# A change to a kernel

A Trainium2 kernel in raw Bass. Each change is traced through the code before it is run; then its result is given, and at the end why.

## The inputs

The reference program's inputs, by name, type and shape:

~~~text
x: float32 [8, 512, 256]
ctx_1024: float32 [8, 512, 256]
L0_attn_Wk: float32 [128, 256]
L0_attn_bk: float32 [128]
L0_attn_Wv: float32 [128, 256]
L0_attn_bv: float32 [128]
L0_attn_Wq: float32 [128, 256]
L0_attn_bq: float32 [128]
L0_attn_Wo: float32 [256, 128]
L0_attn_bo: float32 [256]
L0_xattn_w_q: float32 [256, 256]
L0_xattn_b_q: float32 [256]
L0_xattn_w_k: float32 [256, 256]
L0_xattn_b_k: float32 [256]
L0_xattn_w_v: float32 [256, 256]
L0_xattn_b_v: float32 [256]
L0_xattn_w_o: float32 [256, 256]
L0_xattn_b_o: float32 [256]
L0_ffn_W_qkv: float32 [256, 768]
L0_ffn_b_qkv: float32 [768]
L0_ffn_W_gate: float32 [256, 8]
L0_ffn_b_gate: float32 [8]
L0_ffn_W_experts: float32 [8, 256, 256]
L0_ffn_b_experts: float32 [8, 256]
~~~

## The kernel

This version passes the check below. Parts that the changes do not touch are left out, as marked.

~~~python
from contextlib import ExitStack
import concourse.bass as bass
from concourse import mybir
F32 = mybir.dt.float32
I32 = mybir.dt.int32
F32R = mybir.dt.float32r
ALU = mybir.AluOpType
ACT = mybir.ActivationFunctionType
AX_X = mybir.AxisListType.X
P = 128
B, T, D = 8, 512, 256
DC = D // P
TB = T // P
MEM = 128
H, HD = 16, 16
G, HG = 4, 4
E = 8
TERMS = 3
ROWS = TERMS * HD
VW = HD + 4
SHIFT = 2
SIDES = 2
PAIRS = H // SIDES
HALF = PAIRS // DC
RING = 3
Q_PART = (0, 0, 1)
K_PART = (0, 1, 0)
GATE_W = P // TB
EPS = 1e-5
DECAY, RATE = 0.99, 0.01
A_AT = [0, 512, 896, 1152]
PHASES = [("C", 0)] + [ph for n in range(B - 1) for ph in (("C", n + 1), ("S", n))] + [("S", B - 1)]
PHASE = {ph: p for p, ph in enumerate(PHASES)}
SLOTS = G * TB
MAX_LEAD = 6
GROUPS = G * len(PHASES)
LIN_FIRST = {"q1": (-23, 0), "k1": (-23, 1), "v1": (-22, 0), "s0": (-22, 1), "s1": (-21, 0), "s23": (-21, 1),
             "o1": (-20, 0), "y01": (-19, 0), "y23": (-19, 1), "kc0": (-18, 0), "cv0": (-18, 0), "x0": (-17, 1),
             "x1": (-16, 0), "qc0": (-15, 0), "cv1": (-15, 1), "kc1": (-14, 1), "qc1": (-13, 0),
             "stats01": (-19, 1), "stats23": (-18, 0), "aggr": (-18, 0), "root": (-18, 0), "apply01": (-18, 0),
             "apply23": (-18, 0),
             "x_bias": (-21, 0), "x1_bias": (-17, 0), "load_xT": (-21, 1), "load_x": (-12, 0), "load_ctx": (-12, 0)}
LIN_SECOND = {"q1": (-13, 1), "k1": (-12, 0), "v1": (-14, 0), "s0": (-6, 1), "s1": (-5, 1), "s23": (-4, 1),
              "o1": (-3, 1), "y01": (-1, 1), "y23": (0, 1), "kc0": (2, 1), "x0": (4, 0), "x1": (5, 0), "qc0": (6, 1),
              "cv0": (5, 1), "cv1": (7, 1), "kc1": (9, 1), "qc1": (10, 1),
              "stats01": (0, 0), "stats23": (1, 0), "aggr": (1, 0), "root": (1, 1), "apply01": (2, 0), "apply23": (2, 1),
              "x_bias": (-4, 0), "x1_bias": (24, 0), "load_xT": (-11, 0), "load_x": (3, 0), "load_ctx": (12, 0)}
LIN_THIRD = {"q1": (-37, 1), "k1": (-36, 1), "v1": (-35, 1), "s0": (-34, 0), "s1": (-33, 0), "s23": (-32, 0),
             "o1": (-31, 0), "y01": (-28, 0), "y23": (-25, 0), "x0": (-17, 0), "x1": (-16, 0), "x_bias": (-29, 0)}
LIN = {"q1": (-36, 1), "k1": (-33, 1), "v1": (-32, 1), "s0": (-27, 0), "s1": (-25, 0), "s23": (-24, 0),
# ... lines 51 to 55 left out
MID_LONG = {"hT0": (20, 0), "hT1": (20, 1), "cy0": (21, 1), "cy1": (22, 1), "x2T0": (27, 0), "x2T1": (28, 0),
            "gate": (29, 0), "gateT": (31, 0), "combT": (33, 1), "be0": (36, 0), "be1": (37, 0), "k3c0": (34, 0), "q3c0": (35, 1),
            "v3a": (38, 0), "v3b": (39, 1), "k3c1": (42, 0), "q3c1": (43, 1),
            "stats01": (22, 1), "stats23": (23, 1), "aggr": (24, 0), "root": (24, 1), "apply01": (25, 1),
            "apply23": (26, 0), "g_exp": (32, 0), "choose": (32, 1), "choose_end": (33, 0)}
MID_SHORT = {"hT0": (18, 0), "hT1": (18, 1), "cy0": (19, 0), "cy1": (19, 1), "x2T0": (21, 0), "x2T1": (21, 1),
             "k3c0": (22, 0), "q3c0": (22, 1), "gate": (23, 0), "gateT": (24, 0), "k3c1": (27, 1), "q3c1": (28, 1), "v3a": (29, 1),
             "v3b": (31, 1), "combT": (32, 0), "be0": (33, 0), "be1": (36, 0),
             "stats01": (20, 0), "stats23": (20, 0), "aggr": (20, 0), "root": (20, 1), "apply01": (21, 0),
             "apply23": (21, 0), "g_exp": (25, 0), "choose": (25, 1), "choose_end": (26, 0)}
LAST = {"sum": (3, 0), "stats01": (4, 0), "stats23": (4, 1), "aggr": (5, 0), "root": (5, 1), "apply01": (7, 0),
        "apply23": (8, 0), "out": (9, 0)}
MOE_LONG = [(33, 1), (35, 0)] + [(s, 1) for s in (36, 37, 40, 44, 45, 46, 47, 48, 49, 52)] + \
           [(53, 0), (55, 0), (56, 0), (57, 1)]
MOE_FIRST = [(26, 1), (27, 0), (28, 0), (29, 0), (30, 1), (31, 0), (32, 1), (33, 0), (33, 1), (36, 1), (37, 0),
             (38, 0), (39, 0), (40, 0), (41, 0), (41, 1)]
MOE_LAST_BUT_ONE = [(33, 1), (35, 0)] + [(s, 1) for s in (36, 37, 40, 41)] + [(43, 0), (44, 0)] + \
                   [(s, 1) for s in (44, 45, 46, 47, 48, 49)] + [(52, 0), (52, 1)]
MOE_LAST = [(26, 1), (28, 0), (30, 1)] + [(s, 1) for s in range(32, 45)]
MOE_ENTRIES = TB * E // 2 + 2
UNITS_LIN = ("q1", "k1", "v1", "s0", "s1", "s23", "o1", "y01", "y23", "x0", "x1", "kc0", "qc0", "cv0", "cv1", "kc1", "qc1")
UNITS_MID = ("hT0", "hT1", "cy0", "cy1", "x2T0", "x2T1", "k3c0", "q3c0", "gate", "gateT", "k3c1", "q3c1", "v3a", "v3b",
             "combT", "be0", "be1")
FIRST_HALF, LAST_HALF = 2 * -23, 2 * (SLOTS * len(PHASES) + 10)
def start_of(kind, n):
    return SLOTS * PHASE[kind, n]
def lin_table(n):
    return LIN_FIRST if n == 0 else LIN_SECOND if n == 1 else {**LIN, **LIN_THIRD} if n == 2 else LIN
def lin_at(task, n):
    slot, half = lin_table(n)[task]
    return 2 * (slot + (start_of("C", n) if n >= 2 else 0)) + half
def mid_at(task, n):
    slot, half = (MID_SHORT if n in (0, B - 1) else MID_LONG)[task]
    return 2 * (slot + start_of("C", n)) + half
def last_at(task, n):
    slot, half = LAST[task]
    return 2 * (slot + start_of("S", n) + SLOTS) + half
def moe_at(n, k):
    table = MOE_FIRST if n == 0 else MOE_LAST if n == B - 1 else MOE_LAST_BUT_ONE if n == B - 2 else MOE_LONG
    slot, half = table[k]
    return 2 * (slot + start_of("C", n)) + half
def heads_slot(g):
    return 4 * g + (5 if g in (G * PHASE["C", n] + G - 1 for n in (0, B - 1)) else 6)
def plan_units():
    halves = {t: [] for t in range(FIRST_HALF, LAST_HALF + 1)}
    for g in range(GROUPS):
        halves[2 * (4 * g - 2)].append(("shift", g))
    for n in range(B):
        for k in range(TB * E // 2):
            halves[moe_at(n, k)].append((f"moe{k}", n))
    for n in range(B):
        for task in UNITS_MID:
            halves[mid_at(task, n)].append((task, n))
    for n in range(B):
        for task in UNITS_LIN:
            halves[lin_at(task, n)].append((task, n))
    for g in range(GROUPS):
        halves[2 * heads_slot(g) + 1].append(("heads", g))
    assert max(len(units) for units in halves.values()) <= 2
    return halves
UNITS = plan_units()
ORDER = [unit for t in sorted(UNITS) for unit in UNITS[t]]
PLACE = {unit: u for u, unit in enumerate(ORDER)}
SPLITS = ("kc0", "kc1", "qc0", "qc1", "k3c0", "k3c1", "q3c0", "q3c1")
def own_signal(task):
    return task in SPLITS or task in ("be0", "be1", "shift", "heads", "gateT", "x2T0", "x2T1") or task.startswith("moe")
TAKEN = {unit: sum(not own_signal(ORDER[v][0]) for v in range(u % 2, u + 1, 2)) for u, unit in enumerate(ORDER)}
ENTRY = {}
for unit in ORDER:
    if unit[0].startswith("moe") or unit[0] in ("be0", "be1"):
        ENTRY[unit] = MOE_ENTRIES * unit[1] + sum(1 for other in ENTRY if other[1] == unit[1])
def plan_others():
    halves = {e: {t: [] for t in range(FIRST_HALF, LAST_HALF + 1)} for e in ("dve", "pool", "act", "sp")}
    for n in range(B):
# ... lines 130 to 132 left out
        for task in ("sum", "apply01", "apply23"):
            halves["pool" if n + 1 < B else "dve"][last_at(task, n)].append((task, 2, n))
        for task in ("apply01", "apply23"):
            halves["act"][lin_at(task, n)].append((task, 0, n))
            halves["act"][mid_at(task, n)].append((task, 1, n))
        for task in ("stats01", "stats23", "aggr"):
            halves["dve"][lin_at(task, n)].append((task, 0, n))
            halves["dve"][mid_at(task, n)].append((task, 1, n))
            halves["dve"][last_at(task, n)].append((task, 2, n))
        for task in ("choose", "choose_end"):
# ... lines 143 to 154 left out
    for (task, n), k in ENTRY.items():
# ... lines 156 to 161 left out
OTHERS = plan_others()
FIRST = ("wq1", "wk1", "bq1", "bk1")
EARLY = ("wv1", "bv1", "decay", "wo1", "bo1", "ident")
STAGED = ("we", "wqkv3")
def head_tile(i):
    g, n = i // (HG * TB), i % (HG * TB)
    return g, n // (TB * SIDES), n // SIDES % TB, n % SIDES
def decoder(nc, x, xT, ctxT, w, out):
    with ExitStack() as ctx:
        def sb(name, shape, dt=F32):
            return ctx.enter_context(nc.sbuf_tensor(name, shape, dt))
        def sem(name):
            return ctx.enter_context(nc.semaphore(name))
        W = {name: sb("w_" + name, list(ap.shape)) for name, ap in w.items() if name not in STAGED}
# ... lines 176 to 178 left out
        x_s = sb("x_s", [P, TB, D])
# ... lines 180 to 185 left out
        v1 = lin[:, 1280:1280 + TB * MEM].rearrange("p (n m) -> p n m", n=TB)
# ... lines 187 to 189 left out
        gateT = sb("gateT", [P, P])[:]
        x1 = sb("x1", [P, TB, D])
        x1b = sb("x1b", [P, TB, D])
        x2 = sb("x2", [P, 2, TB, D])
# ... lines 194 to 196 left out
        ks = sb("ks", [P, RING, HALF, T])
# ... lines 198 to 206 left out
        mv = sb("mv", [P, 3, TB, 2])
        var = sb("var", [P, 3, TB])
        rstd = sb("rstd", [P, 3, TB])
# ... lines 210 to 222 left out
        we_part = (sb("we_hi", [P, DC, E * D]), sb("we_lo", [P, DC, E * D]))
        w3_part = (sb("w3_hi", [P, DC, 3 * D]), sb("w3_lo", [P, DC, 3 * D]))
        w3_stage = (heads[:].rearrange("p n d -> p (n d)").rearrange("p (c d) -> p c d", c=DC),
                    moe[:, 0, :].rearrange("p (c d) -> p c d", c=DC))
        W3_COLS = (slice(0, 2 * D), slice(2 * D, 3 * D))
        we_stage = (probs[:].rearrange("p s h t -> p (s h t)")[:, 0:E * D],
                    x2[:].rearrange("p k n d -> p (k n d)"))
        sc = ctx.enter_context(nc.psum_tensor("sc", [P, SIDES, 512], F32))
        mx = ctx.enter_context(nc.psum_tensor("mx", [P, 3, 512], F32))
        ms = ctx.enter_context(nc.psum_tensor("ms", [P, 2, 512], F32))
        op = ctx.enter_context(nc.psum_tensor("op", [P, 512], F32))
        w_first, w_in, w_late, we_in = sem("w_first"), sem("w_in"), sem("w_late"), sem("we_in")
        scaled, we_cut, w3_in, w3_cut, fills = sem("scaled"), sem("we_cut"), sem("w3_in"), sem("w3_cut"), sem("fills")
        x_in, xT_in, ctx_in, y_out = sem("x_in"), sem("xT_in"), sem("ctx_in"), sem("y_out")
# ... lines 237 to 248 left out
        ln_out = [sem(f"ln_out{k}") for k in range(3)]
        zeros, xb_out, x1b_out, x2_high, x2_low = sem("zeros"), sem("xb_out"), sem("x1b_out"), sem("x2_high"), sem("x2_low")
        g_step, g_exp = sem("g_step"), sem("g_exp")
        moe_out, acc = sem("moe_out"), sem("acc")
        LN_STEPS = (12, 12, 10)
        G_STEPS = 12
        LATE = tuple(n for n in w if n not in FIRST + EARLY + STAGED)
        block = ctx.enter_context(nc.Block())
        def unit_bank(unit):
            return ms[:, PLACE[unit] % 2, :]
        def wait_unit(eng, *unit):
            eng.wait_ge(ms_t[PLACE[unit] % 2], PLACE[unit] // 2 + 1)
# ... lines 261 to 275 left out
        def half_stack(task, n):
            return 2 * PHASE["S" if "3" in task else "C", n] + int(task[-1])
        def stack_of(g):
            return 2 * (g // G) + g % G // 2
# ... lines 280 to 309 left out
            def shift(g):
                sp.wait_ge(shift_out, g + 1)
                wide = HG // SIDES
                first = wide * (g % 2)
                for side in range(SIDES):
                    at = 64 * side + ROWS
                    rows = SHIFT * wide * TB
                    sp.dma_start(qs[at:at + SHIFT, stack_of(g) % RING, first:first + wide, :]
                                 .rearrange("a h (n t) -> a (h n) t", n=TB),
                                 shift_r[rows * side:rows * side + rows, g % 2, :]).then_inc(shift_in[g % 2], 16)
            def output(n):
                if n + 1 < B:
                    sp.wait_ge(ln_out[2], TB * (n + 1))
                    sp.dma_start(out[n:n + 1].rearrange("o (n p) d -> p (o n) d", p=P), x2[:, n % 2, :, :]).then_inc(y_out, 16)
                else:
                    for h in range(2):
                        sp.wait_ge(ln_out[2], TB * n + 2 * h + 2)
                        sp.dma_start(out[n:n + 1, 2 * h * P:2 * h * P + 2 * P].rearrange("o (n p) d -> p (o n) d", p=P),
                                     x2[:, n % 2, 2 * h:2 * h + 2, :]).then_inc(y_out, 16)
# ... lines 329 to 353 left out
            def mm(dst, lhsT, rhs, first, last):
                return nc.tensor.matmul(dst, lhsT, rhs, start=first, stop=last, skip_group_check=True)
            def busy(times, wide):
                for _ in range(times):
                    mm(op[:, 0:wide], oT[:, 0:P], oT[:, 0:wide], True, True)
            def project(dst, wt, src, cols):
                for c in range(DC):
                    last = mm(dst, wt[:, c, cols], src[:, c, :], c == 0, c == DC - 1)
                return last
            def project_rows(bank, width, src, wt, cols, blocks):
                for j, t in enumerate(blocks):
                    for c in range(DC):
                        last = mm(bank[:, j * width:(j + 1) * width], src[:, c, t * P:(t + 1) * P], wt[:, c, cols],
                                  c == 0, c == DC - 1)
                return last
            def project_parts(dst, wt, src, cols):
                for m, (i, j) in enumerate(((0, 0), (1, 0), (0, 1))):
                    for c in range(DC):
                        last = mm(dst, wt[j][:, c, cols].bitcast(F32R), src[i][:, c, :].bitcast(F32R),
                                  m == 0 and c == 0, m == 2 and c == DC - 1)
                return last
            def project_part_rows(bank, width, src, wt, cols, blocks):
                for b, t in enumerate(blocks):
                    for m, (i, j) in enumerate(((0, 0), (1, 0), (0, 1))):
                        for c in range(DC):
                            last = mm(bank[:, b * width:(b + 1) * width], src[i][:, c, t * P:(t + 1) * P].bitcast(F32R),
                                      wt[j][:, c, cols].bitcast(F32R), m == 0 and c == 0, m == 2 and c == DC - 1)
                return last
            def gate_blocks(bank, src, wt):
                for i in range(2):
                    for c in range(DC):
                        for t in range(TB):
                            last = mm(bank[GATE_W * t:GATE_W * t + GATE_W, 0:P], wt[:, c, :], src[i][:, c, t * P:t * P + P],
                                      i == 0 and c == 0, i == 1 and c == DC - 1)
                return last
            def transpose_rows(bank, src, c):
                for t in range(TB):
                    last = nc.tensor.transpose(bank[:, t * P:(t + 1) * P], src[:, t, c * P:(c + 1) * P], ident[:])
                return last
# ... lines 393 to 498 left out
            def max_tiles(i):
                g, pair, t, _ = head_tile(i)
                e = stack_of(g)
                if i % 32 == 0:
                    for name in "kq":
                        pe.wait_ge(stack_in[name], 16 * TERMS * SIDES * (e + 1))
                if i >= 2:
                    pe.wait_ge(max_out, i - 1)
                for side in range(SIDES):
                    at = 64 * side
                    mm(mx[:, (i + side) % 3, :], qs[at:at + ROWS, e % RING, 2 * (g % 2) + pair, t * P:t * P + P].bitcast(F32R),
                       ks[at:at + ROWS, e % RING, 2 * (g % 2) + pair, :].bitcast(F32R), True, True).then_inc(max_t, 1)
# ... lines 511 to 523 left out
            def values(s):
                g, kb = s // TB, s % TB
                p = g // G
                pe.wait_ge(exp_out, 2 * s + 2)
                if s % SLOTS == 0:
                    layer, n = PHASES[p]
                    for name in ("cv0", "cv1") if layer == "C" else ("v3a", "v3b"):
                        wait_unit_out(pe, name, n)
                if kb == 0 and g >= 1:
                    pe.wait_ge(oT_out, g)
                for j in range(HG):
                    at = (HG * (g % G) + j) * VW
                    last = mm(op[32 * j:32 * j + 32, :], v2[p % 2][:, kb, at:at + 32],
                              probs[:, (2 * s + j // 2) % 3, j % 2, :], kb == 0, kb == TB - 1)
                last.then_inc(pv, 1)
# ... lines 539 to 564 left out
        def _(act):
            def copy(dst, src, bias=None):
                if bias is None:
                    return nc.scalar.activation(dst, src, ACT.Copy)
                return nc.scalar.activation(dst, src, ACT.Identity, bias=bias, scale=1.0)
            def high(task, n):
                name, c = task[0], int(task[-1])
                e = half_stack(task, n)
                bias = {"kc": W["bk2"], "qc": bq2, "k3": W["bk3"], "q3": bq3}[task[0:2]]
                if e >= 1:
                    act.wait_ge(stack_in[name], 16 * TERMS * SIDES * e)
                wait_unit(act, task, n)
                copy(part[name][:, 0, :].bitcast(F32R), unit_bank((task, n)), bias[:, c:c + 1]).then_inc(part_high[name], 1)
            def take_out(task, n):
                bank = unit_bank((task, n))
                done = ms_out[PLACE[task, n] % 2]
                if task in ("q1", "k1"):
                    if n >= 1:
                        wait_unit(act, "qc1", n - 1)
                    wait_unit(act, task, n)
                    copy(q1T if task == "q1" else k1T, bank, W["b" + task][:, 0:1]).then_inc(done, 1)
                elif task == "o1":
                    wait_unit(act, task, n)
                    copy(o1T[:], bank).then_inc(done, 1)
                elif task in ("x0", "x1"):
                    wait_unit(act, task, n)
                    copy(x1T[:, int(task[1]), :], bank).then_inc(done, 1)
                elif task in ("hT0", "hT1"):
                    wait_unit(act, task, n)
                    copy(headsT[:, int(task[2]), :], bank).then_inc(done, 1)
                elif task in ("x2T0", "x2T1"):
                    wait_unit(act, task, n)
                    copy(x2T_part[0][:, int(task[3]), :].bitcast(F32R), bank).then_inc(x2_high, 1)
                elif task == "gate":
                    wait_unit(act, task, n)
                    copy(gateT, bank[:, 0:P]).then_inc(done, 1)
                elif task == "combT":
                    wait_unit(act, task, n)
                    copy(combT, bank[0:E, :]).then_inc(done, 1)
                elif task in ("be0", "be1"):
                    k = ENTRY[task, n]
                    wait_unit(act, task, n)
                    if k >= 2:
                        act.wait_ge(acc, 2 * (k - 1))
                    copy(moe[:, k % 2, :], bank).then_inc(moe_out, 2)
                elif task.startswith("moe"):
                    k = ENTRY[task, n]
                    t, pair = int(task[3:]) // (E // 2), int(task[3:]) % (E // 2)
                    wait_unit(act, task, n)
                    act.wait_ge(g_step, G_STEPS * (n + 1))
                    if k >= 2:
                        act.wait_ge(acc, 2 * (k - 1))
                    for j in range(2):
                        e = 2 * pair + j
                        nc.scalar.activation(moe[:, k % 2, j * D:j * D + D], bank[:, j * D:j * D + D], ACT.Copy,
                                             scale=comb[:, t, e:e + 1]).then_inc(moe_out, 1)
            def exps(s, h):
                act.wait_ge(score, 2 * s + h + 1)
                if s - 1 + h >= 1:
                    act.wait_ge(pv, s - 1 + h)
                nc.scalar.activation(probs[:, (2 * s + h) % 3, :, :], sc[:], ACT.Exp).then_inc(exp_out, 1)
            def other(task, k, n):
                if task == "oT":
                    act.wait_ge(pv, TB * (k + 1))
                    if k >= 1:
                        wait_unit(act, "heads", k - 1)
                    copy(oT[:], op[:]).then_inc(oT_out, 1)
                elif task in ("apply01", "apply23"):
                    src, dst = ((x_s, x1), (x1b, x2[:, n % 2]))[k]
                    if k == 0 and n >= 1:
                        act.wait_ge(x1b_out, n)
                    if k == 1 and n == 0:
                        act.wait_ge(we_cut, 2 * DC)
                    if k == 1 and n >= 2:
                        act.wait_ge(y_out, 16 * (n - 1))
                    act.wait_ge(ln_step[k], LN_STEPS[k] * (n + 1))
                    for t in (0, 1) if task == "apply01" else (2, 3):
                        nc.scalar.activation(dst[:, t, :], src[:, t, :], ACT.Identity, bias=drop[:, k, t:t + 1],
                                             scale=rstd[:, k, t:t + 1]).then_inc(ln_out[k], 1)
                else:
                    act.wait_ge(g_step, G_STEPS * n + 3)
                    nc.scalar.activation(g_e[:], g_l[:], ACT.Exp).then_inc(g_exp, 1)
            for name in ("bq1", "bk1"):
                act.dma_start(W[name][:], w[name]).then_inc(w_first, 16)
            for name in EARLY:
                if name != "decay":
                    act.dma_start(W[name][:], w[name]).then_inc(w_in, 16)
            act.wait_ge(w_first, 16 * len(FIRST))
            for t in range(FIRST_HALF, LAST_HALF + 1):
                s, h = t // 2, t % 2
                if t == lin_at("y01", 0):
                    act.wait_ge(w_late, 16 * len(LATE))
                    nc.scalar.mul(bq2[:], W["bq2"][:], HD ** -0.5).then_inc(scaled, 1)
                    nc.scalar.mul(bq3[:], W["bq3"][:], HD ** -0.5).then_inc(scaled, 1)
                    nc.scalar.mul(W["wq2"][:], W["wq2"][:], HD ** -0.5).then_inc(scaled, 1)
                    act.wait_ge(w3_in, 16 * 2)
                    nc.scalar.mul(w3_stage[0][:, :, 0:D], w3_stage[0][:, :, 0:D], HD ** -0.5).then_inc(scaled, 1)
                    act.wait_ge(scaled, 4)
                if t == 2 * -12:
                    act.wait_ge(we_in, 16 * DC)
                    for c in range(DC):
                        copy(we_part[0][:, c, :].bitcast(F32R), we_stage[c]).then_inc(we_cut, 1)
                    for k in range(2):
                        copy(w3_part[0][:, :, W3_COLS[k]].bitcast(F32R), w3_stage[k]).then_inc(w3_cut, 1)
                if t == 0:
                    act.wait_ge(we_cut, 2 * DC)
                    act.wait_ge(w3_cut, 4)
                if 0 <= s < SLOTS * len(PHASES):
                    exps(s, h)
                for task, n in UNITS.get(t - 1, []):
# ... lines 675 to 678 left out
                for task, k, n in OTHERS["act"][t]:
                    other(task, k, n)
                if t == lin_at("qc0", 0) + 1:
                    act.wait_ge(fills, 5)
                    act.wait_ge(part_low["q"], 1)
                    for i in range(TERMS):
                        act.dma_start(qs[64 + HD * i:64 + HD * i + HD, 0, :, :],
                                      part["q"][64:128, Q_PART[i], :]).then_inc(stack_in["q"], 16)
        @block.vector
        def _(dve):
            def low(task, n):
                name, c = task[0], int(task[-1])
                e = half_stack(task, n)
                bias = {"kc": W["bk2"], "qc": bq2, "k3": W["bk3"], "q3": bq3}[task[0:2]]
                dve.wait_ge(part_high[name], e + 1)
                nc.vector.scalar_tensor_tensor(out=part[name][:, 1, :].bitcast(F32R), in0=unit_bank((task, n)),
                                               scalar=bias[:, c:c + 1], in1=part[name][:, 0, :], op0=ALU.add,
                                               op1=ALU.subtract).then_inc(part_low[name], 1)
            def values_in(dst, task, n, h, bias):
                return nc.vector.tensor_tensor(
                    dst[:, 2 * h:2 * h + 2, 0:H * VW].rearrange("p n (h d) -> p n h d", h=H)[:, :, :, 0:HD],
                    unit_bank((task, n)).rearrange("p (n h d) -> p n h d", n=2, h=H),
                    bias[:].rearrange("p (o h d) -> p o h d", o=1, h=H).broadcast_to([P, 2, H, HD]), ALU.add)
            def take_out(task, n):
# ... lines 703 to 706 left out
                elif task == "v1":
                    wait_unit(dve, task, n)
                    nc.vector.tensor_tensor(v1, bank.rearrange("p (n m) -> p n m", n=TB),
                                            W["bv1"][:].rearrange("p (o m) -> p o m", o=1).broadcast_to([P, TB, MEM]),
                                            ALU.add).then_inc(done, 1)
                elif task in ("s0", "s1", "s23"):
                    wait_unit(dve, task, n)
# ... lines 714 to 719 left out
                    last.then_inc(done, 1)
                elif task in ("y01", "y23"):
                    h = int(task == "y23")
                    dve.wait_ge(xb_out, n + 1)
                    wait_unit(dve, task, n)
                    nc.vector.tensor_tensor(x_s[:, 2 * h:2 * h + 2, :], bank.rearrange("p (n d) -> p n d", n=2),
                                            x_s[:, 2 * h:2 * h + 2, :], ALU.add).then_inc(done, 1)
                elif task in ("cy0", "cy1"):
                    h = int(task[2])
                    dve.wait_ge(x1b_out, n + 1)
                    wait_unit(dve, task, n)
                    nc.vector.tensor_tensor(x1b[:, 2 * h:2 * h + 2, :], bank.rearrange("p (n d) -> p n d", n=2),
                                            x1b[:, 2 * h:2 * h + 2, :], ALU.add).then_inc(done, 1)
                elif task in ("cv0", "cv1", "v3a", "v3b"):
                    layer, h, bias = ("C", int(task[2]), "bv2") if task[0] == "c" else ("S", int(task == "v3b"), "bv3")
                    p = PHASE[layer, n]
                    if p >= 2:
                        dve.wait_ge(pv, SLOTS * (p - 1))
                    wait_unit(dve, task, n)
                    values_in(v2[p % 2], task, n, h, W[bias]).then_inc(done, 1)
                elif task == "shift":
                    if n >= 2:
                        dve.wait_ge(shift_in[n % 2], 16 * SIDES * (n // 2))
                    wait_unit(dve, task, n)
                    nc.vector.tensor_copy(shift_r[:, n % 2, :], bank[0:SHIFT * HG * TB, 0:P]).then_inc(shift_out, 1)
                elif task == "heads":
                    p, g = n // G, n % G
                    if g == 0 and p >= 1 and PHASES[p - 1][0] == "C":
                        wait_unit(dve, "hT1", PHASES[p - 1][1])
                    wait_unit(dve, task, n)
                    v = bank.rearrange("p (n h d) -> p n h d", n=TB, h=HG)
                    nc.vector.reciprocal(rsum[:, n % 2], v[:, :, :, HD]).then_inc(rs, 1)
                    dve.wait_ge(rs, n + 1)
                    nc.vector.tensor_tensor(heads[:, :, g * HG * HD:(g + 1) * HG * HD].rearrange("p n (h d) -> p n h d", h=HG),
                                            v[:, :, :, 0:HD],
                                            rsum[:, n % 2].rearrange("p n (h o) -> p n h o", o=1).broadcast_to([P, TB, HG, HD]),
                                            ALU.mult).then_inc(heads_out, 1)
                elif task in ("x2T0", "x2T1"):
                    c = int(task[3])
                    dve.wait_ge(x2_high, DC * n + c + 1)
                    nc.vector.tensor_tensor(x2T_part[1][:, c, :].bitcast(F32R), bank, x2T_part[0][:, c, :],
                                            ALU.subtract).then_inc(x2_low, 1)
                elif task == "gateT":
                    wide = [P, TB, E]
                    wait_unit(dve, task, n)
                    nc.vector.tensor_tensor(g_p[:], bank[:, 0:P].rearrange("p (n e) -> p n e", n=TB)[:, :, 0:E],
                                            W["bg"][:].rearrange("p (o e) -> p o e", o=1).broadcast_to(wide),
                                            ALU.add).then_inc(g_step, 1)
                    dve.wait_ge(g_step, G_STEPS * n + 1)
                    nc.vector.tensor_reduce(g_m[:], g_p[:], AX_X, ALU.max).then_inc(g_step, 1)
# ... lines 770 to 772 left out
            def max_tile(i):
                g, pair, t, side = head_tile(i)
                size = HG * TB
                at = side * (size // SIDES) + pair * TB + t
                dve.wait_ge(max_t, i + 1)
                nc.vector.tensor_reduce(maxes[:, g % 2, at:at + 1], mx[:, i % 3, :], AX_X, ALU.max).then_inc(max_out, 1)
                if i % size == size - 1:
                    m = maxes[:, g % 2, :].rearrange("p (s m) -> p s m", s=SIDES)
                    if g >= 2:
                        wait_unit(dve, "shift", g - 2)
                    dve.wait_ge(max_out, i + 1)
                    nc.vector.tensor_scalar(shift_n[:, g % 2, :, 0, :].bitcast(F32R), m, -1.0, None, ALU.mult) \
                        .then_inc(shift_cut, 1)
                    dve.wait_ge(shift_cut, SHIFT * g + 1)
                    nc.vector.scalar_tensor_tensor(out=shift_n[:, g % 2, :, 1, :].bitcast(F32R), in0=m, scalar=-1.0,
                                                   in1=shift_n[:, g % 2, :, 0, :], op0=ALU.mult,
                                                   op1=ALU.subtract).then_inc(shift_cut, 1)
            def norm(task, k, n):
                src = (x_s, x1b, x2[:, n % 2])[k]
                step, base = ln_step[k], LN_STEPS[k] * n
                if task in ("stats01", "stats23"):
                    h = int(task == "stats23")
                    if k == 0:
                        wait_unit_out(dve, ("y01", "y23")[h], n)
                    elif k == 1:
                        wait_unit_out(dve, ("cy0", "cy1")[h], n)
                    else:
                        dve.wait_ge(res_out[2], 2 * n + h + 1)
                    for t in (2 * h, 2 * h + 1):
                        nc.vector.bn_stats(stats[:, k, t, :], src[:, t, :]).then_inc(step, 1)
                else:
                    dve.wait_ge(step, base + TB)
                    for t in range(TB):
                        nc.vector.bn_aggr(mv[:, k, t, :], stats[:, k, t, :]).then_inc(step, 1)
            def last_norm(task, n):
                if task == "sum":
                    dve.wait_ge(acc, 2 * MOE_ENTRIES * (n + 1))
                    dve.wait_ge(heads_out, G * (PHASE["S", n] + 1))
                    for h in range(2):
                        nc.vector.tensor_tensor(x2[:, n % 2, 2 * h:2 * h + 2, :], heads[:, 2 * h:2 * h + 2, :],
                                                x2[:, n % 2, 2 * h:2 * h + 2, :], ALU.add).then_inc(res_out[2], 1)
                else:
                    dve.wait_ge(ln_step[2], LN_STEPS[2] * (n + 1))
                    for t in (0, 1) if task == "apply01" else (2, 3):
                        nc.vector.tensor_scalar(x2[:, n % 2, t, :], x2[:, n % 2, t, :], mv[:, 2, t, 0:1], rstd[:, 2, t:t + 1],
                                                ALU.subtract, ALU.mult).then_inc(ln_out[2], 1)
            def choose(n):
                def g_wait(k):
                    dve.wait_ge(g_step, G_STEPS * n + k)
                wide = [P, TB, E]
                dve.wait_ge(g_exp, n + 1)
                nc.vector.tensor_reduce(g_s[:, 0, :], g_e[:], AX_X, ALU.add).then_inc(g_step, 1)
                g_wait(4)
                nc.vector.reciprocal(g_s[:, 1, :], g_s[:, 0, :]).then_inc(g_step, 1)
                g_wait(5)
                nc.vector.tensor_tensor(g_p[:], g_e[:],
                                        g_s[:, 1, :].rearrange("p (n o) -> p n o", o=1).broadcast_to(wide),
                                        ALU.mult).then_inc(g_step, 1)
                g_wait(6)
                mine = g_p[:].rearrange("p n (e o) -> p n e o", o=1).broadcast_to([P, TB, E, E])
                theirs = g_p[:].rearrange("p n (o e) -> p n o e", o=1).broadcast_to([P, TB, E, E])
                nc.vector.tensor_tensor(above[:], theirs, mine, ALU.is_gt).then_inc(g_step, 1)
                nc.vector.tensor_tensor(tied[:], theirs, mine, ALU.is_equal).then_inc(g_step, 1)
            def choose_end(n):
                def g_wait(k):
                    dve.wait_ge(g_step, G_STEPS * n + k)
# ... lines 839 to 843 left out
                g_wait(9)
                nc.vector.tensor_tensor(above[:], above[:], tied[:], ALU.add).then_inc(g_step, 1)
                g_wait(10)
                nc.vector.tensor_reduce(rank[:], above[:], AX_X, ALU.add).then_inc(g_step, 1)
                g_wait(11)
                if n >= 1:
                    dve.wait_ge(moe_out, 2 * MOE_ENTRIES * n)
                nc.vector.scalar_tensor_tensor(out=comb[:], in0=rank[:], scalar=2.0, in1=g_p[:],
                                               op0=ALU.is_lt, op1=ALU.mult).then_inc(g_step, 1)
            nc.vector.memset(oT[:], 0.0).then_inc(zeros, 1)
            for side in range(SIDES):
                nc.vector.memset(ks[64 * side + 32:64 * side + 64, :, :, :], 1.0).then_inc(fills, 1)
            dve.wait_ge(w_in, 16 * len(EARLY))
            dve.wait_ge(fills, 5)
            for t in range(FIRST_HALF, LAST_HALF + 1):
                s, h = t // 2, t % 2
                if t == lin_at("kc0", 0) + 1:
                    dve.wait_ge(w_late, 16 * len(LATE))
                if t == 0:
                    dve.wait_ge(w3_cut, 4)
                if 0 <= s + MAX_LEAD < SLOTS * len(PHASES):
                    for side in range(SIDES):
                        max_tile(4 * (s + MAX_LEAD) + 2 * h + side)
                for task, n in UNITS.get(t - 1, []):
                    take_out(task, n)
                for task, k, n in OTHERS["dve"][t]:
                    if task == "choose":
                        choose(n)
                    elif task == "choose_end":
                        choose_end(n)
# ... lines 874 to 878 left out
        def _(pool):
            def norm(task, k, n):
                step, base = ln_step[k], LN_STEPS[k] * n
                if task == "sum":
                    pool.wait_ge(acc, 2 * MOE_ENTRIES * (n + 1))
                    pool.wait_ge(heads_out, G * (PHASE["S", n] + 1))
                    for h in range(2):
                        nc.gpsimd.tensor_tensor(x2[:, n % 2, 2 * h:2 * h + 2, :], heads[:, 2 * h:2 * h + 2, :],
                                                x2[:, n % 2, 2 * h:2 * h + 2, :], ALU.add).then_inc(res_out[2], 1)
                elif task == "root":
                    pool.wait_ge(step, base + 8)
                    nc.gpsimd.tensor_scalar(var[:, k, :], mv[:, k, :, 1], EPS, None, ALU.add).then_inc(step, 1)
                    pool.wait_ge(step, base + 9)
                    nc.gpsimd.tensor_tensor(rstd[:, k, :], var[:, k, :], power[:], ALU.pow).then_inc(step, 1)
                    pool.wait_ge(step, base + 10)
                    if k < 2:
                        nc.gpsimd.tensor_scalar(less[:, k, :], mv[:, k, :, 0], -1.0, None, ALU.mult).then_inc(step, 1)
                        pool.wait_ge(step, base + 11)
                        nc.gpsimd.tensor_tensor(drop[:, k, :], less[:, k, :], rstd[:, k, :], ALU.mult).then_inc(step, 1)
                else:
                    pool.wait_ge(step, base + LN_STEPS[k])
                    for t in (0, 1) if task == "apply01" else (2, 3):
                        nc.gpsimd.tensor_scalar(x2[:, n % 2, t, :], x2[:, n % 2, t, :], mv[:, 2, t, 0:1], rstd[:, 2, t:t + 1],
                                                ALU.subtract, ALU.mult).then_inc(ln_out[2], 1)
            def other(task, n):
                if task == "x_bias":
                    pool.wait_ge(x_in, 16 * (n + 1))
                    nc.gpsimd.tensor_tensor(x_s[:], x_s[:],
                                            W["bo1"][:].rearrange("p (o d) -> p o d", o=1).broadcast_to([P, TB, D]),
                                            ALU.add).then_inc(xb_out, 1)
                elif task == "x1_bias":
                    pool.wait_ge(ln_out[0], TB * (n + 1))
                    if n >= 1:
                        pool.wait_ge(ln_out[1], TB * n)
                    nc.gpsimd.tensor_tensor(x1b[:], x1[:],
                                            W["bo2"][:].rearrange("p (o d) -> p o d", o=1).broadcast_to([P, TB, D]),
                                            ALU.add).then_inc(x1b_out, 1)
                elif task in ("be0", "be1"):
                    k, h = ENTRY[task, n], int(task[2])
                    pool.wait_ge(moe_out, 2 * k + 2)
                    if k >= 1:
                        pool.wait_ge(acc, 2 * k)
                    nc.gpsimd.tensor_tensor(x2[:, n % 2, 2 * h:2 * h + 2, :], x2[:, n % 2, 2 * h:2 * h + 2, :],
                                            moe[:, k % 2, :].rearrange("p (n d) -> p n d", n=2), ALU.add).then_inc(acc, 2)
                else:
                    k, t = ENTRY[task, n], int(task[3:]) // (E // 2)
                    for j in range(2):
                        pool.wait_ge(moe_out, 2 * k + j + 1)
                        if k + j >= 1:
                            pool.wait_ge(acc, 2 * k + j)
                        nc.gpsimd.tensor_tensor(x2[:, n % 2, t, :], x2[:, n % 2, t, :], moe[:, k % 2, j * D:j * D + D],
                                                ALU.add).then_inc(acc, 1)
            nc.gpsimd.memset(power[:], -0.5).then_inc(fills, 1)
            for n in range(2):
                nc.gpsimd.memset(v2[n][:], 1.0).then_inc(fills, 1)
            pool.wait_ge(w_in, 16 * len(EARLY))
            pool.wait_ge(fills, 5)
            for t in range(FIRST_HALF, LAST_HALF + 1):
                if t == lin_at("x1_bias", 0):
                    pool.wait_ge(w_late, 16 * len(LATE))
                if t == 2 * -12:
                    for c in range(DC):
                        pool.wait_ge(we_cut, DC + c)
                        nc.gpsimd.tensor_tensor(we_part[1][:, c, :].bitcast(F32R), we_stage[c], we_part[0][:, c, :],
                                                ALU.subtract).then_inc(we_cut, 1)
                    pool.wait_ge(w3_cut, 2)
                    for k in range(2):
                        nc.gpsimd.tensor_tensor(w3_part[1][:, :, W3_COLS[k]].bitcast(F32R), w3_stage[k],
                                                w3_part[0][:, :, W3_COLS[k]], ALU.subtract).then_inc(w3_cut, 1)
                for task, k, n in OTHERS["pool"][t]:
                    if task in ("sum", "root", "apply01", "apply23"):
# ... lines 950 to 952 left out
def by_chunk(a):
    return a.reshape(DC, P, -1).transpose(1, 0, 2)
def head_rows(a):
    return a.reshape(DC, H // DC // SIDES, SIDES, HD, -1).transpose(0, 2, 3, 1, 4).reshape(D, -1)
def kernel(**inputs):
# ... lines 958 to 960 left out
    def arr(name):
        return np.asarray(inputs[name])
    def rows(a):
        return np.broadcast_to(a.reshape(1, -1), (P, a.size))
# ... lines 965 to 990 left out
    ap = {n: nc.dram_tensor(n, a.shape, F32, kind="ExternalInput").ap() for n, a in arrays.items()}
    out = nc.dram_tensor("out_0", x.shape, F32, kind="ExternalOutput").ap()
# ... lines 993 to 996 left out
~~~

## The check

Each version is built for the chip and then run in the instruction-level simulator with its race detector on. The run must end, and the outputs must be finite and agree with the reference within bounds. A version can fail by a data race, a semaphore race, a deadlock, NaN or inf, wrong values, a read of memory that it has not written, or a refusal by the build. The simulator fills memory that was never written with NaN and refuses most reads of bytes that still belong to an earlier tile.

## Change 1, to the kernel above

~~~diff
--- before.py
+++ after.py
@@ -36,15 +36,15 @@
 GROUPS = G * len(PHASES)
 LIN_FIRST = {"q1": (-23, 0), "k1": (-23, 1), "v1": (-22, 0), "s0": (-22, 1), "s1": (-21, 0), "s23": (-21, 1),
              "o1": (-20, 0), "y01": (-19, 0), "y23": (-19, 1), "kc0": (-18, 0), "cv0": (-18, 0), "x0": (-17, 1),
-             "x1": (-16, 0), "qc0": (-15, 0), "cv1": (-15, 1), "kc1": (-14, 1), "qc1": (-13, 0),
-             "stats01": (-19, 1), "stats23": (-18, 0), "aggr": (-18, 0), "root": (-18, 0), "apply01": (-18, 0),
-             "apply23": (-18, 0),
+             "x1": (-16, 0), "qc0": (-15, 0), "cv1": (-15, 1), "kc1": (-14, 1), "qc1": (-7, 1),
+             "stats01": (-19, 1), "stats23": (-18, 0), "aggr": (-18, 0), "root": (-18, 0), "apply01": (-18, 1),
+             "apply23": (-18, 1),
              "x_bias": (-21, 0), "x1_bias": (-17, 0), "load_xT": (-21, 1), "load_x": (-12, 0), "load_ctx": (-12, 0)}
-LIN_SECOND = {"q1": (-13, 1), "k1": (-12, 0), "v1": (-14, 0), "s0": (-6, 1), "s1": (-5, 1), "s23": (-4, 1),
-              "o1": (-3, 1), "y01": (-1, 1), "y23": (0, 1), "kc0": (2, 1), "x0": (4, 0), "x1": (5, 0), "qc0": (6, 1),
+LIN_SECOND = {"q1": (-13, 1), "k1": (-6, 1), "v1": (-14, 0), "s0": (-5, 1), "s1": (-4, 1), "s23": (-3, 1),
+              "o1": (-2, 1), "y01": (-1, 1), "y23": (0, 1), "kc0": (2, 1), "x0": (4, 0), "x1": (5, 0), "qc0": (6, 1),
               "cv0": (5, 1), "cv1": (7, 1), "kc1": (9, 1), "qc1": (10, 1),
               "stats01": (0, 0), "stats23": (1, 0), "aggr": (1, 0), "root": (1, 1), "apply01": (2, 0), "apply23": (2, 1),
-              "x_bias": (-4, 0), "x1_bias": (24, 0), "load_xT": (-11, 0), "load_x": (3, 0), "load_ctx": (12, 0)}
+              "x_bias": (-4, 0), "x1_bias": (30, 0), "load_xT": (-4, 0), "load_x": (3, 0), "load_ctx": (12, 0)}
 LIN_THIRD = {"q1": (-37, 1), "k1": (-36, 1), "v1": (-35, 1), "s0": (-34, 0), "s1": (-33, 0), "s23": (-32, 0),
              "o1": (-31, 0), "y01": (-28, 0), "y23": (-25, 0), "x0": (-17, 0), "x1": (-16, 0), "x_bias": (-29, 0)}
 LIN = {"q1": (-36, 1), "k1": (-33, 1), "v1": (-32, 1), "s0": (-27, 0), "s1": (-25, 0), "s23": (-24, 0),
@@ -58,10 +58,10 @@
             "v3a": (38, 0), "v3b": (39, 1), "k3c1": (42, 0), "q3c1": (43, 1),
             "stats01": (22, 1), "stats23": (23, 1), "aggr": (24, 0), "root": (24, 1), "apply01": (25, 1),
             "apply23": (26, 0), "g_exp": (32, 0), "choose": (32, 1), "choose_end": (33, 0)}
-MID_SHORT = {"hT0": (18, 0), "hT1": (18, 1), "cy0": (19, 0), "cy1": (19, 1), "x2T0": (21, 0), "x2T1": (21, 1),
-             "k3c0": (22, 0), "q3c0": (22, 1), "gate": (23, 0), "gateT": (24, 0), "k3c1": (27, 1), "q3c1": (28, 1), "v3a": (29, 1),
+MID_SHORT = {"hT0": (18, 0), "hT1": (18, 1), "cy0": (19, 0), "cy1": (19, 1), "x2T0": (21, 0), "x2T1": (21, 0),
+             "k3c0": (22, 0), "q3c0": (22, 0), "gate": (23, 0), "gateT": (24, 0), "k3c1": (27, 1), "q3c1": (28, 1), "v3a": (29, 1),
              "v3b": (31, 1), "combT": (32, 0), "be0": (33, 0), "be1": (36, 0),
-             "stats01": (20, 0), "stats23": (20, 0), "aggr": (20, 0), "root": (20, 1), "apply01": (21, 0),
+             "stats01": (19, 1), "stats23": (20, 0), "aggr": (20, 0), "root": (20, 1), "apply01": (21, 0),
              "apply23": (21, 0), "g_exp": (25, 0), "choose": (25, 1), "choose_end": (26, 0)}
 LAST = {"sum": (3, 0), "stats01": (4, 0), "stats23": (4, 1), "aggr": (5, 0), "root": (5, 1), "apply01": (7, 0),
         "apply23": (8, 0), "out": (9, 0)}
@@ -111,11 +111,12 @@
             halves[lin_at(task, n)].append((task, n))
     for g in range(GROUPS):
         halves[2 * heads_slot(g) + 1].append(("heads", g))
-    assert max(len(units) for units in halves.values()) <= 2
+    assert max(len(units) for units in halves.values()) <= 3
     return halves
 UNITS = plan_units()
 ORDER = [unit for t in sorted(UNITS) for unit in UNITS[t]]
 PLACE = {unit: u for u, unit in enumerate(ORDER)}
+NORM = ("stats01", "stats23", "aggr")
 SPLITS = ("kc0", "kc1", "qc0", "qc1", "k3c0", "k3c1", "q3c0", "q3c1")
 def own_signal(task):
     return task in SPLITS or task in ("be0", "be1", "shift", "heads", "gateT", "x2T0", "x2T1") or task.startswith("moe")
@@ -134,7 +135,7 @@
             halves["pool" if n + 1 < B else "dve"][last_at(task, n)].append((task, 2, n))
         for task in ("apply01", "apply23"):
             halves["act"][lin_at(task, n)].append((task, 0, n))
-            halves["act"][mid_at(task, n)].append((task, 1, n))
+            halves["pool" if task == "apply23" and n in (0, B - 1) else "act"][mid_at(task, n)].append((task, 1, n))
         for task in ("stats01", "stats23", "aggr"):
             halves["dve"][lin_at(task, n)].append((task, 0, n))
             halves["dve"][mid_at(task, n)].append((task, 1, n))
@@ -632,7 +633,7 @@
                 elif task in ("apply01", "apply23"):
                     src, dst = ((x_s, x1), (x1b, x2[:, n % 2]))[k]
                     if k == 0 and n >= 1:
-                        act.wait_ge(x1b_out, n)
+                        act.wait_ge(x1b_out, TB * n)
                     if k == 1 and n == 0:
                         act.wait_ge(we_cut, 2 * DC)
                     if k == 1 and n >= 2:
@@ -660,14 +661,9 @@
                     act.wait_ge(w3_in, 16 * 2)
                     nc.scalar.mul(w3_stage[0][:, :, 0:D], w3_stage[0][:, :, 0:D], HD ** -0.5).then_inc(scaled, 1)
                     act.wait_ge(scaled, 4)
-                if t == 2 * -12:
-                    act.wait_ge(we_in, 16 * DC)
-                    for c in range(DC):
-                        copy(we_part[0][:, c, :].bitcast(F32R), we_stage[c]).then_inc(we_cut, 1)
-                    for k in range(2):
-                        copy(w3_part[0][:, :, W3_COLS[k]].bitcast(F32R), w3_stage[k]).then_inc(w3_cut, 1)
                 if t == 0:
                     act.wait_ge(we_cut, 2 * DC)
+                if t == 2 * SLOTS:
                     act.wait_ge(w3_cut, 4)
                 if 0 <= s < SLOTS * len(PHASES):
                     exps(s, h)
@@ -679,11 +675,15 @@
                 for task, k, n in OTHERS["act"][t]:
                     other(task, k, n)
                 if t == lin_at("qc0", 0) + 1:
-                    act.wait_ge(fills, 5)
                     act.wait_ge(part_low["q"], 1)
                     for i in range(TERMS):
                         act.dma_start(qs[64 + HD * i:64 + HD * i + HD, 0, :, :],
                                       part["q"][64:128, Q_PART[i], :]).then_inc(stack_in["q"], 16)
+                    act.wait_ge(we_in, 16 * DC)
+                    for c in range(DC):
+                        copy(we_part[0][:, c, :].bitcast(F32R), we_stage[c]).then_inc(we_cut, 1)
+                    for k in range(2):
+                        copy(w3_part[0][:, :, W3_COLS[k]].bitcast(F32R), w3_stage[k]).then_inc(w3_cut, 1)
         @block.vector
         def _(dve):
             def low(task, n):
@@ -720,13 +720,13 @@
                     last.then_inc(done, 1)
                 elif task in ("y01", "y23"):
                     h = int(task == "y23")
-                    dve.wait_ge(xb_out, n + 1)
+                    dve.wait_ge(xb_out, TB * (n + 1))
                     wait_unit(dve, task, n)
                     nc.vector.tensor_tensor(x_s[:, 2 * h:2 * h + 2, :], bank.rearrange("p (n d) -> p n d", n=2),
                                             x_s[:, 2 * h:2 * h + 2, :], ALU.add).then_inc(done, 1)
                 elif task in ("cy0", "cy1"):
                     h = int(task[2])
-                    dve.wait_ge(x1b_out, n + 1)
+                    dve.wait_ge(x1b_out, TB * (n + 1))
                     wait_unit(dve, task, n)
                     nc.vector.tensor_tensor(x1b[:, 2 * h:2 * h + 2, :], bank.rearrange("p (n d) -> p n d", n=2),
                                             x1b[:, 2 * h:2 * h + 2, :], ALU.add).then_inc(done, 1)
@@ -851,22 +851,30 @@
                 nc.vector.scalar_tensor_tensor(out=comb[:], in0=rank[:], scalar=2.0, in1=g_p[:],
                                                op0=ALU.is_lt, op1=ALU.mult).then_inc(g_step, 1)
             nc.vector.memset(oT[:], 0.0).then_inc(zeros, 1)
-            for side in range(SIDES):
-                nc.vector.memset(ks[64 * side + 32:64 * side + 64, :, :, :], 1.0).then_inc(fills, 1)
             dve.wait_ge(w_in, 16 * len(EARLY))
-            dve.wait_ge(fills, 5)
             for t in range(FIRST_HALF, LAST_HALF + 1):
                 s, h = t // 2, t % 2
                 if t == lin_at("kc0", 0) + 1:
                     dve.wait_ge(w_late, 16 * len(LATE))
-                if t == 0:
+                    dve.wait_ge(fills, 5)
+                if t == 2 * G:
                     dve.wait_ge(w3_cut, 4)
+                units = UNITS.get(t - 1, [])
+                first = [unit for unit in units if h == 0 and unit[0] not in SPLITS + ("x2T0", "x2T1")]
+                soon = [o for o in OTHERS["dve"][t] if h == 0 and o[1] == 1 and o[2] in (0, B - 1) and o[0] in NORM]
+                for task, n in first:
+                    take_out(task, n)
+                for task, k, n in soon:
+                    norm(task, k, n)
                 if 0 <= s + MAX_LEAD < SLOTS * len(PHASES):
                     for side in range(SIDES):
                         max_tile(4 * (s + MAX_LEAD) + 2 * h + side)
-                for task, n in UNITS.get(t - 1, []):
-                    take_out(task, n)
+                for task, n in units:
+                    if (task, n) not in first:
+                        take_out(task, n)
                 for task, k, n in OTHERS["dve"][t]:
+                    if (task, k, n) in soon:
+                        continue
                     if task == "choose":
                         choose(n)
                     elif task == "choose_end":
@@ -896,23 +904,26 @@
                         pool.wait_ge(step, base + 11)
                         nc.gpsimd.tensor_tensor(drop[:, k, :], less[:, k, :], rstd[:, k, :], ALU.mult).then_inc(step, 1)
                 else:
+                    src = x1b if k == 1 else x2[:, n % 2]
+                    if k == 1 and n == 0:
+                        pool.wait_ge(we_cut, 2 * DC)
+                    if k == 1 and n >= 2:
+                        pool.wait_ge(y_out, 16 * (n - 1))
                     pool.wait_ge(step, base + LN_STEPS[k])
                     for t in (0, 1) if task == "apply01" else (2, 3):
-                        nc.gpsimd.tensor_scalar(x2[:, n % 2, t, :], x2[:, n % 2, t, :], mv[:, 2, t, 0:1], rstd[:, 2, t:t + 1],
-                                                ALU.subtract, ALU.mult).then_inc(ln_out[2], 1)
+                        nc.gpsimd.tensor_scalar(x2[:, n % 2, t, :], src[:, t, :], mv[:, k, t, 0:1], rstd[:, k, t:t + 1],
+                                                ALU.subtract, ALU.mult).then_inc(ln_out[k], 1)
             def other(task, n):
                 if task == "x_bias":
                     pool.wait_ge(x_in, 16 * (n + 1))
-                    nc.gpsimd.tensor_tensor(x_s[:], x_s[:],
-                                            W["bo1"][:].rearrange("p (o d) -> p o d", o=1).broadcast_to([P, TB, D]),
-                                            ALU.add).then_inc(xb_out, 1)
+                    for t in range(TB):
+                        nc.gpsimd.tensor_tensor(x_s[:, t, :], x_s[:, t, :], W["bo1"][:], ALU.add).then_inc(xb_out, 1)
                 elif task == "x1_bias":
                     pool.wait_ge(ln_out[0], TB * (n + 1))
                     if n >= 1:
                         pool.wait_ge(ln_out[1], TB * n)
-                    nc.gpsimd.tensor_tensor(x1b[:], x1[:],
-                                            W["bo2"][:].rearrange("p (o d) -> p o d", o=1).broadcast_to([P, TB, D]),
-                                            ALU.add).then_inc(x1b_out, 1)
+                    for t in range(TB):
+                        nc.gpsimd.tensor_tensor(x1b[:, t, :], x1[:, t, :], W["bo2"][:], ALU.add).then_inc(x1b_out, 1)
                 elif task in ("be0", "be1"):
                     k, h = ENTRY[task, n], int(task[2])
                     pool.wait_ge(moe_out, 2 * k + 2)
@@ -931,12 +942,15 @@
             nc.gpsimd.memset(power[:], -0.5).then_inc(fills, 1)
             for n in range(2):
                 nc.gpsimd.memset(v2[n][:], 1.0).then_inc(fills, 1)
+            pool.wait_ge(fills, 3)
+            for side in range(SIDES):
+                nc.gpsimd.memset(ks[64 * side + 32:64 * side + 64, :, :, :], 1.0).then_inc(fills, 1)
             pool.wait_ge(w_in, 16 * len(EARLY))
             pool.wait_ge(fills, 5)
             for t in range(FIRST_HALF, LAST_HALF + 1):
                 if t == lin_at("x1_bias", 0):
                     pool.wait_ge(w_late, 16 * len(LATE))
-                if t == 2 * -12:
+                if t == lin_at("qc0", 0) + 1:
                     for c in range(DC):
                         pool.wait_ge(we_cut, DC + c)
                         nc.gpsimd.tensor_tensor(we_part[1][:, c, :].bitcast(F32R), we_stage[c], we_part[0][:, c, :],
~~~

### Trace

**Step 1. The hunks.**
- LIN tables: `qc1` of n=0 goes from half -26 to -15; `k1` of n=1 from -24 to -13; `s0` to `o1` of n=1, `load_xT`, `x1_bias` and the first apply also move. PSUM banks `ms` and the counts in PLACE and TAKEN follow.
- MID_SHORT: `x2T1` joins `x2T0` at (21,0), `q3c0` joins `k3c0` at (22,0), and `stats01` goes to (19,1).
- The assertion allows three units per half; NORM is a new tuple.
- `apply23`, k=1, goes to Pool for n in (0, 7).
- `x1b_out` and `xb_out` count TB per layer, because the biases run block by block.
- The `we_cut`/`w3_cut` work moves to t=-29; the waits on it move in Act and DVE.
- The `ks` memsets move from DVE to Pool; Act's and DVE's `fills` waits change.
- DVE takes some units and norms ahead of `max_tile`.
- Pool's apply reads `src`, `mv[:, k]` and `rstd[:, k]`.

**Step 2. Does `q1` of n=1 wait for a later unit?** Act runs `wait_unit(act, "qc1", n - 1)` before copying q1. The order is now qc0,0 (-30), cv1,0 (-29), v1,1 (-28), kc1,0 (-27), q1,1 (-25), qc1,0 (-15), k1,1 (-13). Act handles q1,1 at t=-24, so it stops until PE has done a unit placed ten halves later.

With q1,1 at place u, qc1,0 is at u+1 and uses the bank of kc1,0 at u-1. That bank is released at t=-26 by Act's `high` and DVE's `low`, both before Act's stop. The sources of qc1 come from x0 and x1 (-33, -32) and from scaled weights, whose `scaled` wait is at t=-38. The first max pair belongs to s=-6, t=-12. No printed wait between q1,1 and qc1,0 needs Act beyond q1,1. k1,1 needs q1,1's bank, which Act frees after qc1,0. The loop does not close.

**Step 3. Does moving the cut matter to that stop?** Previously the cut was at the top of t=-24; now it is at the end of t=-29, before the stop. It waits `part_low["q"]` 1, fed by DVE at t=-29 after Act's own `high` in that iteration, and `we_in`, a load. Pool waits `we_cut` 2, then 3, and `w3_cut` 2. Act's two increments of each must precede Pool's, so the counts end at 4 and 4 without mixing.

**Step 4. Are staged bytes overwritten early?** `w3_stage` is `heads` and `moe[:, 0]`. The first heads unit is at 2*6+1=13, taken at t=14; DVE waits `w3_cut` 4 at t=8. Act's first `moe` write follows half 53; its wait is at t=32. `probs` is covered by `we_cut` 4 at t=0. Pool's new write of `x2` for n=0 has its own `we_cut` wait. These close.

**Step 5. `fills`.** Five increments remain: power, two `v2`, two `ks`, all on Pool. The `ks` memsets cover partitions 32 to 63 and 96 to 127, overlapping stack rows 32 to 47 and 96 to 111. DVE waits `fills` 5 at t=-35, before `low` of kc0 and before cv0 enters `v2`. The `stack` lines are left out, but the stacked data itself needs `part_low["k"]`, which follows that wait. Act's DMA writes `qs`, which no fill touches, so the dropped Act wait guards nothing printed.

**Step 6. `load_xT`.** For n=1 the last reader is still k1, now -13, and the load is at -8. q1,2 comes at half 23. `load` is left out; the relative order v1, q1, k1, load is kept.

**Step 7. Pool's apply23.** Operands are `x1b`, `x2`, `mv` and `rstd`, all SBUF, with tensor_scalar on Pool. It waits for step 12, which includes the root and all statistics. For n=7 it waits `y_out` 96, the six outputs up to n=5, the last user of slot 1. `ln_out[1]` still rises by four per layer, two from each engine; the printed x1_bias wait, `TB * n`, needs all. Later Pool adds to `x2` wait `moe_out`, which comes from units that need the transposes of `x2`.

**Step 8. Counts of the biases.** Four increments each; the waits `TB * (n + 1)` in y and cy and `TB * n` in Act agree: 4 for n=0, 16 for n=3, 32 for n=7. Each [P, D] slice matches its bias tile.

**Step 9. DVE's reorder.** At t=39 stats01 follows cy0's take. At t=40, `first` takes cy1, then stats23 and aggr run; their waits are on that take and on base+4, both already issued on DVE. `continue` stops a second run. `first` can also move heads ahead of a split in an odd half. Odd halves hold at most two units (the new ones at -15, -13, -9, -7, -5 and -3 stand alone), hence different banks, and neither needs the other's release.

**Step 10. Three units in one half.** Half 44 holds shift 6 (2*(4*6-2)=44), k3c0 and q3c0; half 460 does likewise for n=7. q3c0 reuses shift's bank and must await DVE's take at t=45. There h=1, so `first` is empty and DVE runs tiles 114 and 115 before the take. If PE issues those tiles only in its own half 45, after q3c0, the two engines stop.

PE's main loop is left out. `max_tiles(i)` waits `max_out` i-1, so tiles 114 and 115 may start once 112 is reduced, at DVE's t=44. Issuing one pair ahead is therefore possible, and three `mx` banks allow for it. The printed lines do not settle it; this stays open, with no printed line showing the cycle.

**Step 11. x2T pair.** Both wait for apply01 (Act, t=42) and apply23 (Pool, t=42); their banks differ. DVE takes both at t=43, and k3c0 follows at 44. Nothing circular is printed.

**Step 12. Weighing.** Every printed count and buffer order closes. The riskiest new access is q1,1 held behind qc1,0, closed by the release of kc1,0's bank at t=-26. The remaining threat is a stop at half 44, which depends on the unseen order of PE's max tiles. The forecast is a pass, with a hang as the main alternative.

Verdict before the run: it passes the check (chance of passing: 68 in 100).

### Result

The version passed the check. It also gave the right result on a Trainium2 chip.

## Why change 1 passed

A near version failed with a data race:

~~~text
RaceCondition: Serialization hazard (Pool instruction with Q7 core 2 writing SBUF partitions 32-47 then Pool instruction with Q7 core 0 writing SBUF partitions 32-47): the earlier instruction is Pool instruction #7 and engine Pool is only synchronized with Pool instructions through #4 when the current instruction issues; two Q7 cores both reading, or both writing, the same 16 SBUF partitions at the same time can corrupt data and hang the Pool engine (seen on trn2 hardware). Make the Pool engine wait for the earlier instruction's completion before it issues the current one.
Earlier instruction:
[cut]
~~~

From that version to this one:

~~~diff
--- before.py
+++ after.py
@@ -943,4 +943,5 @@
             for n in range(2):
                 nc.gpsimd.memset(v2[n][:], 1.0).then_inc(fills, 1)
+            pool.wait_ge(fills, 3)
             for side in range(SIDES):
                 nc.gpsimd.memset(ks[64 * side + 32:64 * side + 64, :, :, :], 1.0).then_inc(fills, 1)
~~~

The most fragile place is the move of the `ks` fills from DVE to Pool. `nc.gpsimd.memset(ks[64 * side + 32:64 * side + 64, :, :, :], 1.0)` starts at partition 32, and later at 96, while the `power` and `v2` memsets before it start at partition 0.

Q7 cores are counted from an operand's start partition. Core 2 therefore writes partitions 32-47 of `v2`, and core 0 writes the same partitions of the first `ks` fill. The rule, stated by the message, is that two cores both writing the same 16 partitions at once can corrupt data and hang Pool. The buffers differ; the shared partitions are the hazard. The Trainium skill's GPSIMD page supplies the reason program order does not help: consecutive Pool instructions are no barrier between cores.

`pool.wait_ge(fills, 3)` closes it. `power` and the two `v2` memsets each add one, so every start-0 fill is complete before a `ks` fill issues. The near version lacks only that line; its message names core 2 then core 0 on 32-47, likely a `v2` memset and the side-0 fill. The side-1 fill covers 96-127, disjoint from 32-63. The later `pool.wait_ge(fills, 5)` orders both `ks` fills before Pool's loop, whose printed operands start at partition 0.

The trace in hindsight. The forecast was right, but the trace missed the real risk. Step 5 checked who reads and writes `ks`, and did not mention `pool.wait_ge(fills, 3)` or the cores' partition map; step 12's riskiest access was another one.

Step 9 is right that "`first` can also move heads ahead of a split in an odd half": `first` needs `h == 0`, so t is even and the units come from the odd half t-1. Its list is false: "the new ones at -15, -13, -9, -7, -5 and -3 stand alone" names -15, where no unit was put, and omits k1,1 at -11 (`(-6, 1)`); qc1,0 is at -13 (`(-7, 1)`).

Step 2 is false likewise: "qc1,0 (-15), k1,1 (-13)" should be -13 and -11; step 1 repeats these as "-26 to -15" and "-24 to -13". Step 2's "ten halves later" should be twelve, from -25 to -13. Step 7's "two from each engine" holds only for layers 0 and 7; in the other layers Act makes all four increments.

Step 6's "still k1, now -13" should be -11.

The pass settles step 10's open stop: no deadlock occurred. Steps 5, 6 and 10 rested partly on left-out lines.

To carry over. When fills move to Pool, compare the start partitions of neighbouring Pool instructions: where different starts have two Q7 cores both writing, or both reading, the same 16 partitions, a completion wait or an explicit drain is needed between them even if the buffers differ.
